# A change to a kernel

A Trainium2 kernel in raw Bass. Each change is traced through the code before it is run; then its result is given, and at the end why.

## The inputs

From the reference program:

~~~python
kernel_name = 'mk_macaron_d1_jaxref_r8_1f7a91'
~~~

The reference program's inputs, by name, type and shape:

~~~text
L0_attn_x: float32 [1, 2048, 128]
L0_attn_in_proj_w: float32 [128, 288]
L0_attn_conv_w: float32 [4, 1, 288]
L0_attn_conv_b: float32 [288]
L0_attn_theta: float32 [1, 1, 32, 4, 4]
L0_attn_decay_slopes: float32 [28]
L0_attn_anchor_slopes: float32 [4]
L0_attn_score_scale: float32 [32]
L0_attn_deriv_logits: float32 [3]
L0_attn_norm_scale: float32 [32]
L0_attn_W_re: float32 [16, 4]
L0_attn_W_im: float32 [16, 4]
L0_attn_out_proj_w: float32 [128, 128]
L0_ffn_gate_w: float32 [8, 128]
L0_ffn_gate_b: float32 [8]
L0_ffn_w1: float32 [8, 512, 128]
L0_ffn_b1: float32 [8, 512]
L0_ffn_w2: float32 [8, 128, 512]
L0_ffn_b2: float32 [8, 128]
~~~

## The kernel

This version passes the check below. Parts that the changes do not touch are left out, as marked.

~~~python
from contextlib import ExitStack
import numpy as np
import concourse.bass as bass
from concourse import mybir
F32 = mybir.dt.float32
BF16 = mybir.dt.bfloat16
I32 = mybir.dt.int32
ALU = mybir.AluOpType
ACT = mybir.ActivationFunctionType
AX = mybir.AxisListType
P = 128
L = 2048
D = 128
NT = L // P
GT = 4
NG = NT // GT
CH = GT * P
E = 8
HID = 512
HC = HID // P
NBLK = NT + E - 1
RING = 6
LEAD = 3
TURNS = (NBLK - LEAD) // RING
TAIL = LEAD + TURNS * RING
K = 32
H = D // K
M = 4
ACT_M = (2, 0, 0, 2)
A = 4
CK = 4
PAD = CK - 1
TOTAL = 2 * D + K
V_TILES = (3, 2, 3, 2)
EPS = 1e-5
ROUND = 12582912.0
ROUND_POS = 8388608.0
TWO_PI = float(np.nextafter(np.float32(2 * np.pi), np.float32(0)))
RSQRT_SEED = float(0x5F3759DF)
S_DIV = 1.0 / (2.0 * H * M)
class Steps:
    def __init__(self, engine, semaphore):
        self.engine, self.semaphore, self.count = engine, semaphore, 0
    def did(self, instruction):
        self.count += 1
        instruction.then_inc(self.semaphore, 1)
    def wait(self):
        self.engine.wait_ge(self.semaphore, self.count)
    def then(self, instruction):
        self.did(instruction)
        self.wait()
def build(nc, x, gate_w, gate_b, w1, b1, w2, b2, in_w, conv_w, conv_b, theta, score_par, deriv,
          norm_scale, w_reim, out_w, out):
    with ExitStack() as ctx:
        def sb(name, shape, dt=F32):
            return ctx.enter_context(nc.sbuf_tensor(name, shape, dt))
        def pb(name, shape=(P, 512), dt=F32):
            return ctx.enter_context(nc.psum_tensor(name, list(shape), dt))
        def sem(name):
            return ctx.enter_context(nc.semaphore(name))
        pairs = nc.dram_tensor("pairs", (L, 2 * D), F32, kind="Internal").ap()
        x1_rows = nc.dram_tensor("x1_rows", (L, D), F32, kind="Internal").ap()
# ... lines 63 to 82 left out
        before = sb("before", [P, P], BF16)
# ... lines 84 to 97 left out
        head_i = sb("head_i", [P, 1], I32)
        xr = sb("xr", [P, NT, D])
        xn = sb("xn", [P, NT, D])
        rows = sb("rows", [P, RING, 2, D])
        res = sb("res", [P, NBLK, D])
        st = sb("st", [P, NT, 6])
        ln = sb("ln", [P, 8, NT])
        lg = sb("lg", [P, E, NT])
        oh = sb("oh", [P, E, NT], BF16)
# ... lines 107 to 115 left out
        exp_i = sb("exp_i", [1, NBLK], I32)
        xT = sb("xT", [P, PAD + L])
        xsT = sb("xsT", [P, 2, P])
        w1_now = sb("w1_now", [P, 2, HID])
        hT = sb("hT", [P, 2, HID])
        zs = sb("zs", [P, PAD + CH])
        sx = sb("sx", [P, CH])
        pw = sx
        val = sb("val", [P, 2, CH])
        gate = sb("gate", [P, NG, CH])
        in_blk = val[:, :, :].rearrange("p i n -> p (i n)").bitcast(BF16)[:, 0:NT * 3 * NBLK].rearrange(
            "p (n i b) -> p n i b", i=3, b=NBLK)
        ub = sb("ub", [P, M, CH])
        vb = sb("vb", [P, M, CH])
        sn = res[:, 0:NT, :].rearrange("p n d -> p (n d)").rearrange("p (m t) -> p m t", m=M)
        cs = sb("cs", [P, 2, M, CH])
        pos = hT[:, 0, :]
        ga = sb("ga", [P, 2, CH])
        g_sb = w1_now[:, 1, :]
        den = sb("den", [P, CH])
        earlier = sb("earlier", [P, P])
        ygt = hT[:, 1, :]
        imb = sb("imb", [P, M, CH])
        num = sb("num", [P, 2 * M, CH])
        carry = sb("carry", [P, 2 * M, 1])
        sq = sb("sq", [P, 2 * M, CH])
        nw = sb("nw", [P, 3, P + 2 * GT])
        rs = rows[:, 0:2, :, :].rearrange("p r i (k h) -> p (r i) k h", h=H)
        ln1 = sb("ln1", [P, 5])
        p_t = pb("p_t")
        p_m = pb("p_m")
        p_a = pb("p_a")
        p_b = pb("p_b")
        p_c = pb("p_c")
        p_d = pb("p_d")
        p_y = pb("p_y")
        p_x = pb("p_x")
        in_slot = w1_now[:, :, :].rearrange("p i n -> p (i n)").bitcast(BF16).rearrange("p (s n) -> p s n", n=NT)
        INV = p_c[:, 0:2 * NBLK].rearrange("p (i b) -> p i b", b=NBLK)
        p_h = (p_a, p_b)
        p_xs, p_ys = (p_x, p_t), (p_y, p_m)
        p_hd = (p_y, p_x)
        p_turned = lambda q: (p_t, p_d, p_c, p_b)[q % NG] if q < 2 * NG or q == 3 * NG - 1 else p_t
        LOG = p_a[:, 0:P].rearrange("p (n e) -> p n e", e=E)
        RANK = p_m[:, P:2 * P].rearrange("p (e n) -> p e n", e=E)
        TOT = p_m[:, 2 * P:3 * P].rearrange("p (e n) -> p e n", e=E)
        BEFORE = p_m[:, 0:1]
        SQS = p_m[:, 3 * P:4 * P]
        s_x = [sem(f"s_x{g}") for g in range(NG)]
        s_small = sem("s_small")
        s_w1 = sem("s_w1")
        s_w2 = sem("s_w2")
        s_b = sem("s_b")
# ... lines 169 to 179 left out
        xn_ready = sem("xn_ready")
        xna_ready = sem("xna_ready")
        rstd_ready = sem("rstd_ready")
        xt_done = sem("xt_done")
        xT_ready = sem("xT_ready")
# ... lines 185 to 225 left out
        im_ready = sem("im_ready")
        re_ready = sem("re_ready")
        re_sums = sem("re_sums")
        im_sums = sem("im_sums")
        sums_ready = sem("sums_ready")
        before_done = sem("before_done")
        den_ready = sem("den_ready")
        den2_ready = sem("den2_ready")
        sq_ready = sem("sq_ready")
        w_done = sem("w_done")
        sq_done = sem("sq_done")
        rs_ready = sem("rs_ready")
        rsp_done = sem("rsp_done")
        yt_ready = sem("yt_ready")
        o_done = sem("o_done")
        dve_step = sem("dve_step")
        pool_step = sem("pool_step")
        act_step = sem("act_step")
        N_SMALL = 12 * 16
        def xn_waits(engine, q, n):
            f, g = divmod(q, NG)
            if f < 2:
                by_v = sum(V_TILES) * f + sum(V_TILES[:g])
                engine.wait_ge(xn_ready, by_v + min(n + 1, V_TILES[g]))
                if n >= V_TILES[g]:
                    engine.wait_ge(xna_ready, GT * q - by_v + n + 1 - V_TILES[g])
            elif g == NG - 2:
                engine.wait_ge(xn_ready, 2 * sum(V_TILES) + n + 1)
            else:
                engine.wait_ge(xna_ready, 2 * (NT - sum(V_TILES)) + GT * min(g, 2) + n + 1)
        block = ctx.enter_context(nc.Block())
        @block.sync
        def _(sp):
            x_v = x.rearrange("(n p) d -> p n d", p=P)
            x1_v = x1_rows.rearrange("(n p) d -> p n d", p=P)
            for g in range(NG):
                sp.dma_start(xr[:, GT * g:GT * (g + 1), :], x_v[:, GT * g:GT * (g + 1), :]).then_inc(s_x[g], 16)
            for dst, src in ((gw_sb[:, :], gate_w), (gb_sb[:, :], gate_b.broadcast_to([P, E])),
                             (inw_sb[:, :], in_w),
                             (cw_sb[:, :, :].rearrange("p a b -> p (a b)"), conv_w.broadcast_to([P, CK * 2 * D])),
                             (cbv_sb[:, 0:1], conv_b[:, 0:D].rearrange("a p -> p a")),
                             (cbv_sb[:, 1:2], conv_b[:, D:2 * D].rearrange("a p -> p a")),
                             (th_sb[:, :], theta), (sp_sb[:, :], score_par),
                             (dl_sb[:, :], deriv.broadcast_to([P, 3])),
                             (ns_sb[:, :, :], norm_scale), (wri_sb[:, :, :, :], w_reim),
                             (ow_sb[:, :], out_w)):
                sp.dma_start(dst, src).then_inc(s_small, 16)
            sp.dma_start(w1_sb[:, :, :], w1).then_inc(s_w1, 16)
            sp.dma_start(b1_sb[:, :, :], b1).then_inc(s_b, 16)
            sp.dma_start(b2_sb[:, :, :].rearrange("p e d -> p (e d)"), b2.broadcast_to([P, E * D])).then_inc(s_b, 16)
            def store_pairs(f):
                for g in range(NG):
                    t = slice(GT * g, GT * (g + 1))
                    if f == 0:
                        sp.wait_ge(s_x[g], 16)
                        xn_waits(sp, g, GT - 1)
                    else:
                        sp.wait_ge(x_ready, g + 1)
                        xn_waits(sp, 2 * NG + g, GT - 1)
                    sp.dma_start(pairs_v[:, t, 0, :], xn[:, t, :]).then_inc(s_pairs, 16)
                    sp.dma_start(pairs_v[:, t, 1, :], xr[:, t, :]).then_inc(s_pairs, 16)
            store_pairs(0)
            sp.dma_start(w2_sb[:, :, :, :], w2).then_inc(s_w2, 16)
            sp.wait_ge(s_scat, 16 * NBLK)
            for g in range(NG):
                t = slice(GT * g, GT * (g + 1))
                sp.dma_start(xr[:, t, :], x1_v[:, t, :]).then_inc(s_x1[g], 16)
            store_pairs(1)
        @block.gpsimd
        def _(pool):
# ... lines 296 to 350 left out
            def token_blocks(f):
                pool.wait_ge(slot_ready, f + 1)
                col = lambda ap: ap.rearrange("p (n a) -> p n a", a=1).broadcast_to([P, NT, NBLK])
                g_.tensor_tensor(in_blk[:, :, 0, :], in_blk[:, :, 2, :], col(tile_no[:, :]), ALU.mult).then_inc(in_blk_ready, 1)
                g_.tensor_scalar(in_blk[:, :, 1, :], in_blk[:, :, 2, :], tok_no[:, 0:1], 0.0, ALU.mult, ALU.add).then_inc(in_blk_ready, 1)
            def blocks(f):
                b0 = NBLK * f
                dst = (x1_rows, out)[f]
                def gather(b):
                    g_.indirect_dma_start(out=rows[:, b % RING, :, :].rearrange("p i d -> p (i d)"), out_offset=None, in_=pairs[:, :],
                                          in_offset=bass.IndirectOffsetOnAxis(ap=tok_i[:, b:b + 1], axis=0),
                                          bounds_check=L - 1, oob_is_err=False).then_inc(s_rows[b % RING], 16)
                def scatter(b):
                    pool.wait_ge(yb_ready, b + b0 + 1)
                    g_.indirect_dma_start(out=dst[:, :], out_offset=bass.IndirectOffsetOnAxis(ap=tok_i[:, b:b + 1], axis=0),
                                          in_=res[:, b, :], in_offset=None,
                                          bounds_check=L - 1, oob_is_err=False).then_inc(s_scat, 16)
                pool.wait_ge(tok_ready, f + 1)
                pool.wait_ge(s_pairs, 16 * 2 * NG * (f + 1))
                for b in range(RING):
                    gather(b)
                for b in range(NBLK):
                    scatter(b)
                    if b + RING < NBLK:
                        gather(b + RING)
            def phases(c):
                x_c = val[:, c % 2, :]
                pool.wait_ge(val_ready, c + 1)
                if c >= 1:
                    pool.wait_ge(r_ready, c)
                else:
                    pool.wait_ge(dmix_ready, 1)
                    pool.wait_ge(th_ready, 1)
                for m in range(M - ACT_M[c]):
                    g_.tensor_scalar(ub[:, m, :], x_c, th_sb[:, m:m + 1], 0.0, ALU.mult, ALU.add).then_inc(u_ready, 1)
                if c >= 2:
                    pool.wait_ge(g_ready, c - 1)
                ga_c = ga[:, c % 2, :]
                steps.then(g_.tensor_scalar(ga_c, x_c, dmix[:, 6:7], dmix[:, 4:5], ALU.mult, ALU.add))
                g_.tensor_tensor(ga_c, ga_c, x_c, ALU.mult).then_inc(poly_ready, 1)
            def imag(c):
                pool.wait_ge(g_ready, c + 1)
                pool.wait_ge(sin_ready, c + 1)
                if c >= 1:
                    pool.wait_ge(im_sums, M * c)
                g_.tensor_tensor(imb[:, :, :], sn[:, :, :],
                                 g_sb.rearrange("p (a n) -> p a n", a=1).broadcast_to([P, M, CH]), ALU.mult).then_inc(im_ready, 1)
            def add_squares(c):
                for i in (0, M):
                    pool.wait_ge(sq_ready, 2 * c + 1 + i // M)
                    steps.then(g_.tensor_tensor(sq[:, i:i + 2, :], sq[:, i:i + 2, :], sq[:, i + 2:i + 4, :], ALU.add))
                    g_.tensor_tensor(sq[:, i, :], sq[:, i, :], sq[:, i + 1, :], ALU.add).then_inc(sqs_ready, 1)
# ... lines 403 to 406 left out
            phases(0)
            phases(1)
            imag(0)
            phases(2)
            imag(1)
            for c in range(NG):
                add_squares(c)
                if c + 3 < NG:
                    phases(c + 3)
                if c + 2 < NG:
                    imag(c + 2)
            token_blocks(1)
            blocks(1)
            pool.wait_ge(s_scat, 16 * 2 * NBLK)
        @block.scalar
        def _(act):
            steps = Steps(act, act_step)
            def normalise(f):
                act.wait_ge(rstd_ready, f + 1)
                if f:
                    act.wait_ge(xt_done, NG)
                    act.wait_ge(s_pairs, 16 * 2 * NG)
                for g in range(NG):
                    for n in range(GT * g + V_TILES[g], GT * (g + 1)):
                        nc.scalar.activation(xn[:, n, :], xr[:, n, :], ACT.Identity, scale=ln[:, 6, n:n + 1],
                                             bias=ln[:, 3, n:n + 1]).then_inc(xna_ready, 1)
            def normalise_group(g, i):
                act.wait_ge(rstd_ready, 3 + min(g, 2))
                act.wait_ge(xt_done, 2 * NG)
                for n in range(GT):
                    a = GT * i + n
                    nc.scalar.activation(xn[:, GT * g + n, :], xr[:, GT * g + n, :], ACT.Identity, scale=nw[:, 1, P + a:P + a + 1],
                                         bias=ln[:, 3, a:a + 1]).then_inc(xna_ready, 1)
            def to_free(q):
                g = q % NG
                act.wait_ge(xt_done, q + 1)
                nc.scalar.copy(xT[:, PAD + CH * g:PAD + CH * (g + 1)], p_turned(q)[:, :]).then_inc(xT_ready, 1)
            normalise(0)
            to_free(0)
            to_free(1)
            act.wait_ge(pre_dve, 1)
            nc.scalar.activation(ln1[:, 1:2], ln1[:, 0:1], ACT.Exp, scale=-1.0).then_inc(pre_act, 1)
            act.wait_ge(pre_dve, 2)
            nc.scalar.activation(dl_sb[:, :], dl_sb[:, :], ACT.Exp).then_inc(pre_act, 1)
            to_free(2)
            to_free(3)
            act.wait_ge(pre_dve, 3)
            nc.scalar.activation(tw[:, :], pos[:, :], ACT.Exp, scale=ln1[:, 0:1]).then_inc(pre_act, 1)
            def blocks(f):
                b0 = NBLK * f
                def copy_x(b, r):
                    act.wait_ge(tx_done, b + b0 + 1)
                    if isinstance(b, int) and r + b0 >= 2:
                        act.wait_ge(h_done, b + b0 - 1)
                    nc.scalar.copy(xsT[:, r % 2, :], p_xs[r % 2][:, 0:P]).then_inc(xsT_ready, 1)
                def copy_w1(b, r):
                    e = act.value_load(exp_i[0:1, bass.ds(b, 1)], min_val=0, max_val=E - 1)
                    if isinstance(b, int) and r + b0 >= 2:
                        act.wait_ge(h_done, b + b0 - 1)
                    nc.scalar.copy(w1_now[:, r % 2, :], w1_sb[:, bass.ds(e, 1), :].rearrange("p a h -> p (a h)")).then_inc(w1_ready, 1)
                act.wait_ge(tok_ready, f + 1)
                if f == 0:
                    act.wait_ge(s_w1, 16)
                copy_w1(0, 0)
                copy_x(0, 0)
                copy_w1(1, 1)
                copy_x(1, 1)
                for b in range(LEAD):
                    copy_x(b + 2, b + 2)
                    copy_w1(b + 2, b + 2)
                with act.Fori(0, TURNS) as t:
                    for r in range(LEAD, LEAD + RING):
                        copy_x(t * RING + (r + 2), r + 2)
                        copy_w1(t * RING + (r + 2), r + 2)
            def values(c):
                act.wait_ge(zv_done, c + 1)
                if c >= 2:
                    act.wait_ge(poly_ready, c - 1)
                    act.wait_ge(ua_ready, sum(ACT_M[:c - 1]))
                nc.scalar.activation(val[:, c % 2, :], p_a[:, :], ACT.Identity, bias=cbv_sb[:, 0:1]).then_inc(val_ready, 1)
            def score_copy():
                act.wait_ge(s_done, 1)
                nc.scalar.copy(zs[:, 0:PAD], p_y[:, 0:PAD]).then_inc(zs_ready, 1)
                nc.scalar.copy(zs[:, PAD:PAD + CH], p_x[:, :]).then_inc(zs_ready, 1)
            def score_exp():
                act.wait_ge(sx_ready, 1)
                nc.scalar.activation(sx[:, :], sx[:, :], ACT.Exp).then_inc(ex_ready, 1)
            def gates(c):
                act.wait_ge(zg_done, c + 1)
                nc.scalar.activation(gate[:, c, :], p_b[:, :], ACT.Silu, bias=cbv_sb[:, 1:2]).then_inc(gate_ready, 1)
            def phases(c):
                if not ACT_M[c]:
                    return
                act.wait_ge(val_ready, c + 1)
                if c >= 1:
                    act.wait_ge(r_ready, c)
                act.wait_ge(th_ready, 1)
                for m in range(M - ACT_M[c], M):
                    nc.scalar.activation(ub[:, m, :], val[:, c % 2, :], ACT.Identity, scale=th_sb[:, m:m + 1]).then_inc(ua_ready, 1)
            def round_phase(c):
                act.wait_ge(u_ready, M * (c + 1) - sum(ACT_M[:c + 1]))
                act.wait_ge(ua_ready, sum(ACT_M[:c + 1]))
                if c >= 1:
                    act.wait_ge(sin_ready, c)
                nc.scalar.activation(vb[:, :, :], ub[:, :, :], ACT.Identity, bias=round_c[:, :]).then_inc(v_ready, 1)
            def trig(c):
                act.wait_ge(r_ready, c + 1)
                if c >= 2:
                    act.wait_ge(re_sums, M * (c - 1))
                nc.scalar.activation(cs[:, c % 2, :, :], vb[:, :, :], ACT.Abs).then_inc(abs_ready, 1)
                if c >= 1:
                    act.wait_ge(im_ready, c)
                nc.scalar.activation(sn[:, :, :], vb[:, :, :], ACT.Sin, scale=-TWO_PI).then_inc(sin_ready, 1)
                act.wait_ge(abs_ready, c + 1)
                nc.scalar.activation(cs[:, c % 2, :, :], cs[:, c % 2, :, :], ACT.Sin, scale=-TWO_PI, bias=half_pi[:, :]).then_inc(cos_ready, 1)
            def den_squares():
                act.wait_ge(den_ready, 1)
                nc.scalar.activation(den[:, :], den[:, :], ACT.Square, scale=float(np.sqrt(EPS / S_DIV))).then_inc(den2_ready, 1)
            def squares(c):
                if c >= 1:
                    act.wait_ge(sq_done, c)
                act.wait_ge(re_sums, M * (c + 1))
                nc.scalar.activation(sq[:, 0:M, :], num[:, 0:M, :], ACT.Square).then_inc(sq_ready, 1)
                act.wait_ge(im_sums, M * (c + 1))
                nc.scalar.activation(sq[:, M:2 * M, :], num[:, M:2 * M, :], ACT.Square).then_inc(sq_ready, 1)
            blocks(0)
            normalise(1)
            to_free(NG)
            to_free(NG + 1)
            values(0)
            score_copy()
            phases(0)
            round_phase(0)
            score_exp()
            values(1)
            gates(0)
            trig(0)
            phases(1)
            round_phase(1)
            den_squares()
            values(2)
            for c in range(NG):
                if c + 1 < NG:
                    trig(c + 1)
                if c + 3 < NG:
                    values(c + 3)
                if c + 2 < NG:
                    phases(c + 2)
                    round_phase(c + 2)
                if c + 1 < NG:
                    gates(c + 1)
                squares(c)
                if c in (2, 3):
                    normalise_group(c - 2, 0)
                    to_free(2 * NG + c - 2)
            normalise_group(NG - 1, 1)
            to_free(3 * NG - 2)
            to_free(3 * NG - 1)
            blocks(1)
        @block.tensor
        def _(pe):
            mm = nc.tensor.matmul
            pe.wait_ge(const_ready, 1)
            def keep_warm(n):
                ones = ones_b[:, :].rearrange("p (a n) -> p a n", a=1).broadcast_to([P, GT, P])
                for _ in range(n):
                    mm(p_b[:, :], ones_b[:, :], ones, start=True, stop=True)
            def turn(q):
                if 2 * NG < q < 3 * NG - 1:
                    pe.wait_ge(xT_ready, q - 2)
                for n in range(GT):
                    xn_waits(pe, q, n)
                    last = nc.tensor.transpose(p_turned(q)[:, P * n:P * (n + 1)], xn[:, GT * (q % NG) + n, :], ident[:, :])
                last.then_inc(xt_done, 1)
            def xT_wait(q):
                if NG + 2 <= q < 2 * NG:
                    pe.wait_ge(xTv_ready, q - NG - 1)
                else:
                    pe.wait_ge(xT_ready, q + 1 if q < 2 * NG else q - 1)
            def logits(q):
                g = q % NG
                xT_wait(q)
                if q >= 2 * NG:
                    pe.wait_ge(val_ready, NG)
                for n in range(GT * g, GT * (g + 1)):
                    last = mm(LOG[:, n, :], xT[:, PAD + P * n:PAD + P * (n + 1)], gw_sb[:, :], start=True, stop=True)
                last.then_inc(lg_done, 1)
            def ranks(f):
                pe.wait_ge(oh_ready, f + 1)
                oh_v = oh[:, :, :].rearrange("p e n -> p (e n)")
                mm(p_m[:, P:2 * P], before[:, :], oh_v, start=True, stop=True)
                mm(p_m[:, 2 * P:3 * P], ones_b[:, :], oh_v, start=True, stop=True).then_inc(rank_done, 1)
            def slot_tokens(f):
                pe.wait_ge(in_blk_ready, 2 * (f + 1))
                pe.wait_ge(in_slot_ready, f + 1)
                for n in range(NT):
                    last = mm(p_c[:, 0:2 * NBLK], in_slot[:, :, n], in_blk[:, n, 0:2, :].rearrange("p i b -> p (i b)"),
                              start=(n == 0), stop=(n == NT - 1))
                last.then_inc(inv_done, 1)
            def blocks(f):
                b0 = NBLK * f
                def turn_x(b, r, t=0):
                    gathers = f * ((NBLK - r % RING + RING - 1) // RING) + r // RING + 1
                    pe.wait_ge(s_rows[r % RING], t * 16 + 16 * gathers)
                    nc.tensor.transpose(p_xs[r % 2][:, 0:P], rows[:, r % RING, 0, :], ident[:, :]).then_inc(tx_done, 1)
                def expert(b):
                    return pe.value_load(exp_i[0:1, bass.ds(b, 1)], min_val=0, max_val=E - 1)
                def hidden(b, r):
                    pe.wait_ge(xsT_ready, b + b0 + 1)
                    pe.wait_ge(w1_ready, b + b0 + 1)
                    for j in range(HC):
                        last = mm(p_h[r % 2][:, P * j:P * (j + 1)], w1_now[:, r % 2, P * j:P * (j + 1)], xsT[:, r % 2, :], start=True, stop=True)
                    last.then_inc(h_done, 1)
                def expert_out(b, r, e):
                    pe.wait_ge(hT_ready, b + b0 + 1)
                    if r + b0 >= 2:
                        pe.wait_ge(yb_ready, b + b0 - 1)
                    for j in range(HC):
                        last = mm(p_ys[r % 2][:, 0:P], hT[:, r % 2, P * j:P * (j + 1)],
                                  w2_sb[:, bass.ds(e, 1), j, :].rearrange("p a d -> p (a d)"),
                                  start=(j == 0), stop=(j == HC - 1))
                    last.then_inc(y_done, 1)
                pe.wait_ge(ids_ready, f + 1)
                turn_x(0, 0)
                turn_x(1, 1)
                hidden(0, 0)
                pe.wait_ge(s_w2, 16)
                for b in range(LEAD):
                    e = expert(b)
                    turn_x(b + 2, b + 2)
                    hidden(b + 1, b + 1)
                    expert_out(b, b, e)
                with pe.Fori(0, TURNS) as t:
                    for r in range(LEAD, LEAD + RING):
                        e = expert(t * RING + r)
                        turn_x(t * RING + (r + 2), r + 2, t)
                        hidden(t * RING + (r + 1), r + 1)
                        expert_out(t * RING + r, r, e)
                for b in range(TAIL, NBLK):
                    if b + 1 < NBLK:
                        hidden(b + 1, b + 1)
                    expert_out(b, b, expert(b))
            def scores():
                for c in range(NG):
                    mm(p_x[K * c:K * (c + 1), :], inw_sb[:, 2 * D:TOTAL], xT[:, PAD + CH * c:PAD + CH * (c + 1)], start=True, stop=True)
                    last = mm(p_y[K * c:K * (c + 1), 0:PAD], inw_sb[:, 2 * D:TOTAL], xT[:, CH * c:CH * c + PAD], start=True, stop=True)
                last.then_inc(s_done, 1)
            def project_values(c):
                if c >= 1:
                    pe.wait_ge(val_ready, c)
                for j in range(CK):
                    last = mm(p_a[:, :], cw_sb[:, j, 0:D], xT[:, CH * c + j:CH * c + j + CH], start=(j == 0), stop=(j == CK - 1))
                last.then_inc(zv_done, 1)
            def project_gates(c):
                if c >= 1:
                    pe.wait_ge(gate_ready, c)
                for j in range(CK):
                    last = mm(p_b[:, :], cw_sb[:, j, D:2 * D], xT[:, CH * c + j:CH * c + j + CH], start=(j == 0), stop=(j == CK - 1))
                last.then_inc(zg_done, 1)
            def spread(dst, src):
                return nc.tensor.transpose(dst, src.rearrange("p k h -> p (k h)"), ident[:, :])
            def weights(c):
                pe.wait_ge(pw_ready, 1)
                if c >= 1:
                    pe.wait_ge(g_ready, c)
                rows_c = slice(K * c, K * (c + 1))
                mm(p_c[:, :], expand[rows_c, :], pw[rows_c, :], start=True, stop=True).then_inc(pwp_done, 1)
            def group_sums():
                pe.wait_ge(sums_ready, 1)
                mm(BEFORE, earlier[:, :], den[:, CH - 1:CH], start=True, stop=True).then_inc(before_done, 1)
            def square_sums(c):
                pe.wait_ge(den2_ready, 1)
                pe.wait_ge(sqs_ready, 2 * (c + 1))
                if c >= 1:
                    pe.wait_ge(rs_ready, c)
                for n in range(GT):
                    t, rows_c = slice(P * n, P * (n + 1)), slice(K * c, K * (c + 1))
                    mm(SQS[:, K * n:K * (n + 1)], sq[:, 0, t], head_mask[:, :], start=True, stop=False)
                    mm(SQS[:, K * n:K * (n + 1)], sq[:, M, t], head_mask[:, :], start=False, stop=False)
                    last = mm(SQS[:, K * n:K * (n + 1)], den[rows_c, t], ident[rows_c, rows_c], start=False, stop=True)
                last.then_inc(sq_done, 1)
            def spread_rs(c):
                pe.wait_ge(rs_ready, c + 1)
                if c >= 1:
                    pe.wait_ge(x_ready, c)
                for n in range(GT):
                    last = spread(p_d[:, P * n:P * (n + 1)], rs[:, n, :, :])
                last.then_inc(rsp_done, 1)
            def heads(c):
                if c >= 2:
                    pe.wait_ge(yt_ready, c - 1)
                else:
                    pe.wait_ge(zs_ready, 2)
                for i in range(2 * M):
# ... lines 701 to 708 left out
                last.then_inc(w_done, 1)
            def outputs(c):
                pe.wait_ge(yt_ready, c + 1)
                for n in range(GT):
                    last = mm(p_d[:, P * n:P * (n + 1)], ygt[:, P * n:P * (n + 1)], ow_sb[:, :], start=True, stop=True)
                last.then_inc(o_done, 1)
            pe.wait_ge(s_x[0], 16)
            keep_warm(18)
            for q in range(NG):
                turn(q)
            pe.wait_ge(s_small, N_SMALL)
            for q in range(NG):
                logits(q)
            ranks(0)
            keep_warm(20)
            slot_tokens(0)
            keep_warm(16)
            blocks(0)
            pe.wait_ge(s_x1[0], 16)
            keep_warm(24)
            turn(NG)
            turn(NG + 1)
            turn(NG + 2)
            turn(NG + 3)
            pe.wait_ge(wbd_ready, 2 * M)
            xT_wait(NG)
            project_values(0)
            xT_wait(NG + 1)
            xT_wait(2 * NG - 1)
            scores()
            project_values(1)
            project_gates(0)
            weights(0)
            project_values(2)
            group_sums()
            weights(1)
            project_gates(1)
            project_values(3)
            for c in range(NG + 1):
                if c == NG - 1:
                    keep_warm(12)
                    square_sums(c - 1)
                if c < NG:
                    heads(c)
                if c == NG - 1:
                    logits(2 * NG)
                if c == NG:
                    keep_warm(12)
                if c >= 1:
                    spread_rs(c - 1)
                if c + 2 < NG:
                    weights(c + 2)
                if c in (2, 3):
                    turn(2 * NG + c - 2)
                if c >= 1:
                    outputs(c - 1)
                if c + 2 < NG:
                    project_gates(c + 2)
                if c == NG - 1:
                    square_sums(NG - 1)
            logits(2 * NG + 1)
            keep_warm(18)
            turn(3 * NG - 2)
            turn(3 * NG - 1)
            logits(3 * NG - 2)
            logits(3 * NG - 1)
            ranks(1)
            keep_warm(10)
            slot_tokens(1)
            keep_warm(16)
            blocks(1)
        @block.vector
        def _(dve):
            steps = Steps(dve, dve_step)
            v = nc.vector
            ts, tt, stt = v.tensor_scalar, v.tensor_tensor, v.scalar_tensor_tensor
            def over(ap, n):
                return ap.rearrange("p (a m) -> p a m", a=1).broadcast_to([ap.shape[0], n, ap.shape[1]])
            def each(ap, n):
                return ap.rearrange("p (m a) -> p m a", a=1).broadcast_to([ap.shape[0], ap.shape[1], n])
            def rsqrt(y, a, t):
                steps.then(ts(y.bitcast(I32), a.bitcast(I32), -0.5, RSQRT_SEED, ALU.mult, ALU.add))
                for _ in range(3):
                    steps.then(stt(t, y, -0.5, y, ALU.mult, ALU.mult))
                    steps.then(tt(t, t, a, ALU.mult))
                    steps.then(stt(y, t, 1.5, y, ALU.add, ALU.mult))
            def row_stats(n0, nt, loads=None):
                for n in range(n0, n0 + nt):
                    if loads and n % GT == 0:
                        dve.wait_ge(loads[n // GT], 16)
                    steps.did(v.bn_stats(st[:, n, :], xr[:, n, :]))
            def moments(n0, nt, var):
                tiles, at = slice(0, nt), slice(n0, n0 + nt)
                steps.wait()
                steps.did(tt(ln[:, 0, tiles], st[:, at, 1], st[:, at, 4], ALU.subtract))
                steps.did(tt(ln[:, 1, tiles], st[:, at, 1], st[:, at, 4], ALU.add))
                steps.then(tt(ln[:, 2, tiles], st[:, at, 2], st[:, at, 5], ALU.add))
                steps.did(stt(ln[:, 3, tiles], ln[:, 0, tiles], 0.25, ln[:, 0, tiles], ALU.mult, ALU.mult))
                steps.did(ts(ln[:, 4, tiles], ln[:, 1, tiles], 0.5, None, ALU.mult))
                steps.then(ts(ln[:, 2, tiles], ln[:, 2, tiles], 1.0 / D, EPS, ALU.mult, ALU.add))
                steps.then(tt(var, ln[:, 2, tiles], ln[:, 3, tiles], ALU.add))
            def normalise(q, n0, rstd, ahead=0):
                tiles = range(V_TILES[q % NG] if q < 2 * NG else GT)
                for n in tiles:
                    ts(xn[:, n0 + n, :], xr[:, n0 + n, :], ln[:, 4, ahead + n:ahead + n + 1], rstd[:, ahead + n:ahead + n + 1],
                       ALU.subtract, ALU.mult).then_inc(xn_ready, 1)
            def norm(f):
                row_stats(0, NT, (s_x, s_x1)[f])
                moments(0, NT, ln[:, 5, :])
                rsqrt(ln[:, 6, :], ln[:, 5, :], ln[:, 7, :])
                stt(ln[:, 3, :], ln[:, 4, :], -1.0, ln[:, 6, :], ALU.mult, ALU.mult).then_inc(rstd_ready, 1)
                if f:
                    dve.wait_ge(xt_done, NG)
                    dve.wait_ge(s_pairs, 16 * 2 * NG)
                for g in range(NG):
                    normalise(NG * f + g, GT * g, ln[:, 6, :], GT * g)
            def route(f):
                dve.wait_ge(lg_done, NG * (f + 1))
# ... lines 827 to 843 left out
                steps.then(tt(re8[:, 2, :], re8[:, 1, :], re8[:, 0, :], ALU.subtract))
                steps.then(stt(rt[:, 0, :, :], each(re8[:, 2, :], NT), float(P), rt[:, 0, :, :], ALU.mult, ALU.add))
                steps.then(tt(rt[:, 0, :, :], rt[:, 0, :, :], oh[:, :, :], ALU.mult))
                steps.then(v.tensor_reduce(mx[:, :], rt[:, 0, :, :].rearrange("p e n -> p n e"), AX.X, ALU.add))
                steps.then(ts(slot_b[:, :], mx[:, :], 1.0 / P, 1.0 / (2 * P) - 0.5, ALU.mult, ALU.add))
                steps.then(ts(slot_b[:, :], slot_b[:, :], ROUND, ROUND, ALU.add, ALU.subtract))
                tt(in_blk[:, :, 2, :], each(slot_b[:, :], NBLK), over(blk_no[:, :], NT), ALU.is_equal).then_inc(slot_ready, 1)
                steps.then(stt(slot_s[:, :], slot_b[:, :], -float(P), mx[:, :], ALU.mult, ALU.add))
                if f == 0:
                    dve.wait_ge(wbd_ready, 2 * M)
                tt(in_slot, over(slot_s[:, :], P), slot_no[:, :, :], ALU.is_equal).then_inc(in_slot_ready, 1)
                steps.then(v.tensor_reduce(exp_f[:, :], cmp_b[:, :, :], AX.X, ALU.add))
                ts(exp_i[:, :], exp_f[:, :], float(E - 1), None, ALU.min).then_inc(ids_ready, 1)
                dve.wait_ge(inv_done, f + 1)
                steps.then(stt(inv[:, 0, :], INV[:, 0, :], 0.0, no_tok[:, :], ALU.is_equal, ALU.mult))
                steps.then(stt(inv[:, 0, :], INV[:, 0, :], float(P), inv[:, 0, :], ALU.mult, ALU.add))
                stt(tok_i[:, :], inv[:, 0, :], -float(P), INV[:, 1, :], ALU.add, ALU.add).then_inc(tok_ready, 1)
                dve.wait_ge(ids_ready, f + 1)
                dve.wait_ge(tok_ready, f + 1)
            def blocks(f):
                b0 = NBLK * f
                def relu(b, r):
                    e = dve.value_load(exp_i[0:1, bass.ds(b, 1)], min_val=0, max_val=E - 1)
                    dve.wait_ge(h_done, b + b0 + 1)
                    if isinstance(b, int) and r + b0 >= 2:
                        dve.wait_ge(y_done, b + b0 - 1)
                    for j in range(HC):
                        last = ts(hT[:, r % 2, P * j:P * (j + 1)], p_h[r % 2][:, P * j:P * (j + 1)],
                                  b1_sb[:, bass.ds(e, 1), j], 0.0, ALU.add, ALU.max)
                    last.then_inc(hT_ready, 1)
                    return e
                def add_x(b, r, e):
                    tt(rows[:, r % RING, 1, :], rows[:, r % RING, 1, :],
                       b2_sb[:, bass.ds(e, 1), :].rearrange("p a d -> p (a d)"), ALU.add).then_inc(xb_ready, 1)
                def sums(b, r):
                    dve.wait_ge(y_done, b + b0 + 1)
                    dve.wait_ge(xb_ready, b + b0 + 1)
                    stt(res[:, bass.ds(b, 1), :].rearrange("p a d -> p (a d)"), p_ys[r % 2][:, 0:P], 0.5,
                        rows[:, r % RING, 1, :], ALU.mult, ALU.add).then_inc(yb_ready, 1)
                if f == 0:
                    dve.wait_ge(s_b, 32)
                    dve.wait_ge(b2_ready, 1)
                add_x(0, 0, relu(0, 0))
                for b in range(LEAD):
                    add_x(b + 1, b + 1, relu(b + 1, b + 1))
                    sums(b, b)
                with dve.Fori(0, TURNS) as t:
                    for r in range(LEAD, LEAD + RING):
                        e = relu(t * RING + (r + 1), r + 1)
                        add_x(t * RING + (r + 1), r + 1, e)
                        sums(t * RING + r, r)
                for b in range(TAIL, NBLK):
                    if b + 1 < NBLK:
                        add_x(b + 1, b + 1, relu(b + 1, b + 1))
                    sums(b, b)
            def prelude():
                dve.wait_ge(s_small, N_SMALL)
                dve.wait_ge(pos_ready, NG)
                slope = sp_sb[:, CK + 2:CK + 3]
                ts(ln1[:, 0:1].bitcast(I32), slope.bitcast(I32), 0x7FFFFFFF, None, ALU.bitwise_and).then_inc(pre_dve, 1)
                steps.then(v.tensor_reduce(dmix[:, 0:1], dl_sb[:, :], AX.X, ALU.max))
                ts(dl_sb[:, :], dl_sb[:, :], dmix[:, 0:1], None, ALU.subtract).then_inc(pre_dve, 1)
                steps.then(ts(head_i[:, :], head_i[:, :], K - 1, None, ALU.bitwise_and))
                steps.then(ts(anchor[:, 0:1], head_i[:, :], float(K - A), None, ALU.is_ge))
                steps.did(ts(anchor[:, 1:2], anchor[:, 0:1], 2.0, -1.0, ALU.mult, ALU.add))
                steps.then(ts(anchor[:, 2:3], anchor[:, 0:1], -float(L - 1), float(L - 1), ALU.mult, ALU.add))
                steps.did(ts(pos[:, :], pos[:, :], anchor[:, 1:2], anchor[:, 2:3], ALU.mult, ALU.add))
                dve.wait_ge(pre_act, 1)
                steps.then(ts(ln1[:, 2:3], ln1[:, 1:2], 2.0, None, ALU.add))
                steps.then(v.reciprocal(ln1[:, 2:3], ln1[:, 2:3]))
                steps.then(tt(ln1[:, 1:2], ln1[:, 1:2], ln1[:, 2:3], ALU.mult))
                steps.then(tt(ln1[:, 2:3], ln1[:, 1:2], ln1[:, 1:2], ALU.mult))
                steps.then(ts(ln1[:, 3:4], ln1[:, 2:3], 1.0 / 15, None, ALU.mult))
                for n in range(13, 1, -2):
                    steps.then(stt(ln1[:, 3:4], ln1[:, 3:4], 1.0 / n, ln1[:, 2:3], ALU.add, ALU.mult))
                steps.then(stt(ln1[:, 3:4], ln1[:, 3:4], 1.0, ln1[:, 1:2], ALU.add, ALU.mult))
                steps.then(ts(ln1[:, 4:5], slope, 0.0, None, ALU.max))
                stt(ln1[:, 0:1], ln1[:, 3:4], -2.0, ln1[:, 4:5], ALU.mult, ALU.subtract).then_inc(pre_dve, 1)
                dve.wait_ge(pre_act, 2)
                steps.then(v.tensor_reduce(dmix[:, 1:2], dl_sb[:, :], AX.X, ALU.add))
                steps.then(v.reciprocal(dmix[:, 2:3], dmix[:, 1:2]))
                steps.then(ts(dmix[:, 3:6], dl_sb[:, :], dmix[:, 2:3], None, ALU.mult))
                ts(dmix[:, 6:7], dmix[:, 5:6], -1.0, None, ALU.mult).then_inc(dmix_ready, 1)
                dve.wait_ge(dmix_ready, 1)
            def score_weights():
                tap = lambda j: sp_sb[:, j:j + 1]
                dve.wait_ge(zs_ready, 2)
                steps.then(ts(sx[:, :], zs[:, PAD:PAD + CH], tap(CK - 1), sp_sb[:, CK:CK + 1], ALU.mult, ALU.add))
                for j in range(CK - 1):
                    steps.then(stt(sx[:, :], zs[:, j:j + CH], tap(j), sx[:, :], ALU.mult, ALU.add))
                steps.then(ts(sx[:, :], sx[:, :], sp_sb[:, CK + 1:CK + 2], -20.0, ALU.mult, ALU.max))
                ts(sx[:, :], sx[:, :], 20.0, None, ALU.min).then_inc(sx_ready, 1)
            def time_weights():
                dve.wait_ge(ex_ready, 1)
                dve.wait_ge(pre_act, 3)
                tt(pw[:, :], sx[:, :], tw[:, :], ALU.mult).then_inc(pw_ready, 1)
            def reduce_phase(c):
                dve.wait_ge(v_ready, c + 1)
                stt(vb[:, :, :], vb[:, :, :], ROUND, ub[:, :, :], ALU.subtract, ALU.subtract).then_inc(r_ready, 1)
            def envelope(c):
                dve.wait_ge(poly_ready, c + 1)
                dve.wait_ge(pwp_done, c + 1)
                if c >= 1:
                    dve.wait_ge(im_ready, c)
                stt(g_sb, ga[:, c % 2, :], dmix[:, 3:4], p_c[:, :], ALU.add, ALU.mult).then_inc(g_ready, 1)
            def den_sums():
                v.tensor_tensor_scan(den[:, :], pw[:, :], pw[:, :], 0.0, ALU.add, ALU.bypass).then_inc(sums_ready, 1)
                dve.wait_ge(before_done, 1)
                ts(den[:, :], den[:, :], BEFORE, 1e-4, ALU.add, ALU.max).then_inc(den_ready, 1)
            def real(c):
                dve.wait_ge(cos_ready, c + 1)
                dve.wait_ge(g_ready, c + 1)
                tt(cs[:, c % 2, :, :], cs[:, c % 2, :, :], over(g_sb, M), ALU.mult).then_inc(re_ready, 1)
            def running_sums(c):
                dve.wait_ge(re_ready, c + 1)
                if c >= 1:
                    dve.wait_ge(sq_ready, 2 * c)
                    dve.wait_ge(w_done, c)
                for m in range(M):
                    v.tensor_tensor_scan(num[:, m, :], cs[:, c % 2, m, :], cs[:, c % 2, m, :], carry[:, m, :], ALU.add, ALU.bypass).then_inc(re_sums, 1)
                dve.wait_ge(im_ready, c + 1)
                for m in range(M):
                    v.tensor_tensor_scan(num[:, M + m, :], imb[:, m, :], imb[:, m, :], carry[:, M + m, :], ALU.add, ALU.bypass).then_inc(im_sums, 1)
                dve.wait_ge(re_sums, M * (c + 1))
                dve.wait_ge(im_sums, M * (c + 1))
                steps.then(v.tensor_copy(carry[:, 0:2 * M, :], num[:, 0:2 * M, CH - 1:CH]))
            def attend(c):
                dve.wait_ge(o_done, c + 1)
                t = slice(GT * c, GT * (c + 1))
                tt(xr[:, t, :], xr[:, t, :], p_d[:, :].rearrange("p (n d) -> p n d", d=D), ALU.add).then_inc(x_ready, 1)
                dve.wait_ge(x_ready, c + 1)
                row_stats(GT * c, GT)
            def tail(c_rs, groups):
                nt = GT * len(groups)
                if groups:
                    moments(GT * groups[0], nt, nw[:, 0, P:P + nt])
                if c_rs is not None:
                    dve.wait_ge(sq_done, c_rs + 1)
                    steps.then(ts(nw[:, 0, 0:P], SQS, S_DIV, None, ALU.mult))
                used = slice(P if c_rs is None else 0, P + nt)
                rsqrt(nw[:, 1, used], nw[:, 0, used], nw[:, 2, used])
                if c_rs is not None:
                    if c_rs >= 1:
                        dve.wait_ge(rsp_done, c_rs)
                    v.tensor_copy(rs[:, :, :, :].rearrange("p n k h -> p (n k) h"), each(nw[:, 1, 0:P], H)).then_inc(rs_ready, 1)
                if groups:
                    stt(ln[:, 3, 0:nt], ln[:, 4, 0:nt], -1.0, nw[:, 1, P:P + nt], ALU.mult, ALU.mult).then_inc(rstd_ready, 1)
                if len(groups) > 1:
                    dve.wait_ge(xt_done, 2 * NG)
                    normalise(2 * NG + groups[0], GT * groups[0], nw[:, 1, P:P + nt])
            def gated(c):
                dve.wait_ge(w_done, c + 1)
                dve.wait_ge(gate_ready, c + 1)
                if c >= 1:
                    dve.wait_ge(o_done, c)
                steps.then(tt(ygt, gate[:, c, :], p_hd[c % 2][:, :], ALU.mult))
                dve.wait_ge(rsp_done, c + 1)
                tt(ygt, ygt, p_d[:, :], ALU.mult).then_inc(yt_ready, 1)
            norm(0)
            prelude()
            route(0)
            blocks(0)
            norm(1)
            for g in (2, 3):
                dve.wait_ge(xt_done, NG + g + 1)
                v.tensor_copy(xT[:, PAD + CH * g:PAD + CH * (g + 1)], p_turned(NG + g)[:, :]).then_inc(xTv_ready, 1)
            score_weights()
            reduce_phase(0)
            time_weights()
            envelope(0)
            den_sums()
            real(0)
            reduce_phase(1)
            for c in range(NG + 2):
                if c < NG:
                    running_sums(c)
                if c + 1 < NG:
                    envelope(c + 1)
                    real(c + 1)
                if c >= 2:
                    attend(c - 2)
                if c >= 1:
                    tail(c - 1 if c <= NG else None, {2: [0], 3: [1], NG + 1: [NG - 2, NG - 1]}.get(c, []))
                if c + 2 < NG:
                    reduce_phase(c + 2)
                if 1 <= c <= NG:
                    gated(c - 1)
            route(1)
            blocks(1)
def kernel(**inputs):
    import concourse.bacc as _bacc
    from concourse.bass_utils import run_bass_kernel_spmd as _run
    a = {k.removeprefix("L0_"): np.asarray(v) for k, v in inputs.items()}
    wri = np.stack([a["attn_W_re"].reshape(H, M, H), a["attn_W_im"].reshape(H, M, H)], axis=1)
    slopes = np.concatenate([a["attn_decay_slopes"], a["attn_anchor_slopes"]])
    ns = a["attn_norm_scale"].reshape(2, H, M).transpose(1, 0, 2)
    heads = np.concatenate([a["attn_conv_w"].reshape(CK, TOTAL)[:, 2 * D:], a["attn_conv_b"][None, 2 * D:],
                            a["attn_score_scale"][None], slopes[None]]).T
    arrays = {
        "x": a["attn_x"].reshape(L, D),
        "gate_w": a["ffn_gate_w"].T,
        "gate_b": a["ffn_gate_b"].reshape(1, E),
        "w1": a["ffn_w1"].transpose(2, 0, 1),
        "b1": a["ffn_b1"].reshape(E, HC, P).transpose(2, 0, 1),
        "w2": a["ffn_w2"].reshape(E, D, HC, P).transpose(3, 0, 2, 1),
        "b2": a["ffn_b2"].reshape(1, E * D),
        "in_w": a["attn_in_proj_w"],
        "conv_w": a["attn_conv_w"].reshape(CK, TOTAL)[:, :2 * D].reshape(1, CK * 2 * D),
        "conv_b": a["attn_conv_b"].reshape(1, TOTAL),
# ... lines 1053 to 1061 left out
    args = [nc.dram_tensor(f"in_{k}", v.shape, mybir.dt.from_np(v.dtype), kind="ExternalInput").ap()
            for k, v in arrays.items()]
    out = nc.dram_tensor("out_x", (L, D), F32, kind="ExternalOutput").ap()
# ... lines 1065 to 1068 left out
~~~

## The check

Each version is built for the chip and then run in the instruction-level simulator with its race detector on. The run must end, and the outputs must be finite and agree with the reference within bounds. A version can fail by a data race, a semaphore race, a deadlock, NaN or inf, wrong values, a read of memory that it has not written, or a refusal by the build. The simulator fills memory that was never written with NaN and refuses most reads of bytes that still belong to an earlier tile. The race detector takes semaphore waits and drains, with what follows from them, as order. Queue order serves between TensorE's matmuls and transposes, except in the row-tile case below; on another engine it does not order a compute instruction's write after an earlier compute instruction's read, whatever the distance. It also counts as data races, when nothing orders them, two engines on one PSUM bank and 32-partition quadrant, reads included; two matmuls from different row tiles of one tiling mode into one bank and quadrant; and two Pool instructions in which different Q7 cores both read or both write the same 16 partitions, the cores being counted from each operand's start partition. A wait on an engine's compute instruction covers its earlier compute instructions. Most reads of SBUF or PSUM bytes last written under another tensor's name are refused, padding included.

## Change 1, to the kernel above

~~~diff
--- before.py
+++ after.py
@@ -139,7 +139,7 @@
         num = sb("num", [P, 2 * M, CH])
         carry = sb("carry", [P, 2 * M, 1])
         sq = sb("sq", [P, 2 * M, CH])
-        nw = sb("nw", [P, 3, P + 2 * GT])
+        nw = sb("nw", [P, 3, P + GT])
         rs = rows[:, 0:2, :, :].rearrange("p r i (k h) -> p (r i) k h", h=H)
         ln1 = sb("ln1", [P, 5])
         p_t = pb("p_t")
@@ -249,10 +249,10 @@
                 engine.wait_ge(xn_ready, by_v + min(n + 1, V_TILES[g]))
                 if n >= V_TILES[g]:
                     engine.wait_ge(xna_ready, GT * q - by_v + n + 1 - V_TILES[g])
-            elif g == NG - 2:
+            elif g == NG - 1:
                 engine.wait_ge(xn_ready, 2 * sum(V_TILES) + n + 1)
             else:
-                engine.wait_ge(xna_ready, 2 * (NT - sum(V_TILES)) + GT * min(g, 2) + n + 1)
+                engine.wait_ge(xna_ready, 2 * (NT - sum(V_TILES)) + GT * g + n + 1)
         block = ctx.enter_context(nc.Block())
         @block.sync
         def _(sp):
@@ -430,13 +430,12 @@
                     for n in range(GT * g + V_TILES[g], GT * (g + 1)):
                         nc.scalar.activation(xn[:, n, :], xr[:, n, :], ACT.Identity, scale=ln[:, 6, n:n + 1],
                                              bias=ln[:, 3, n:n + 1]).then_inc(xna_ready, 1)
-            def normalise_group(g, i):
-                act.wait_ge(rstd_ready, 3 + min(g, 2))
+            def normalise_group(g):
+                act.wait_ge(rstd_ready, 3 + g)
                 act.wait_ge(xt_done, 2 * NG)
                 for n in range(GT):
-                    a = GT * i + n
-                    nc.scalar.activation(xn[:, GT * g + n, :], xr[:, GT * g + n, :], ACT.Identity, scale=nw[:, 1, P + a:P + a + 1],
-                                         bias=ln[:, 3, a:a + 1]).then_inc(xna_ready, 1)
+                    nc.scalar.activation(xn[:, GT * g + n, :], xr[:, GT * g + n, :], ACT.Identity, scale=nw[:, 1, P + n:P + n + 1],
+                                         bias=ln[:, 3, n:n + 1]).then_inc(xna_ready, 1)
             def to_free(q):
                 g = q % NG
                 act.wait_ge(xt_done, q + 1)
@@ -533,13 +532,13 @@
             normalise(1)
             to_free(NG)
             to_free(NG + 1)
+            score_copy()
             values(0)
-            score_copy()
             phases(0)
+            score_exp()
             round_phase(0)
-            score_exp()
+            gates(0)
             values(1)
-            gates(0)
             trig(0)
             phases(1)
             round_phase(1)
@@ -557,9 +556,9 @@
                     gates(c + 1)
                 squares(c)
                 if c in (2, 3):
-                    normalise_group(c - 2, 0)
+                    normalise_group(c - 2)
                     to_free(2 * NG + c - 2)
-            normalise_group(NG - 1, 1)
+            normalise_group(NG - 2)
             to_free(3 * NG - 2)
             to_free(3 * NG - 1)
             blocks(1)
@@ -732,12 +731,12 @@
             turn(NG + 3)
             pe.wait_ge(wbd_ready, 2 * M)
             xT_wait(NG)
-            project_values(0)
             xT_wait(NG + 1)
             xT_wait(2 * NG - 1)
             scores()
+            project_values(0)
+            project_gates(0)
             project_values(1)
-            project_gates(0)
             weights(0)
             project_values(2)
             group_sums()
@@ -758,7 +757,7 @@
                     spread_rs(c - 1)
                 if c + 2 < NG:
                     weights(c + 2)
-                if c in (2, 3):
+                if 2 <= c < NG:
                     turn(2 * NG + c - 2)
                 if c >= 1:
                     outputs(c - 1)
@@ -767,10 +766,11 @@
                 if c == NG - 1:
                     square_sums(NG - 1)
             logits(2 * NG + 1)
-            keep_warm(18)
             turn(3 * NG - 2)
+            keep_warm(4)
+            logits(3 * NG - 2)
+            keep_warm(14)
             turn(3 * NG - 1)
-            logits(3 * NG - 2)
             logits(3 * NG - 1)
             ranks(1)
             keep_warm(10)
@@ -973,24 +973,25 @@
                 tt(xr[:, t, :], xr[:, t, :], p_d[:, :].rearrange("p (n d) -> p n d", d=D), ALU.add).then_inc(x_ready, 1)
                 dve.wait_ge(x_ready, c + 1)
                 row_stats(GT * c, GT)
-            def tail(c_rs, groups):
-                nt = GT * len(groups)
-                if groups:
-                    moments(GT * groups[0], nt, nw[:, 0, P:P + nt])
+            def tail(c_rs, c_ln):
+                if c_ln is not None:
+                    if c_rs is None:
+                        dve.wait_ge(xna_ready, 2 * (NT - sum(V_TILES)) + GT * (NG - 1))
+                    moments(GT * c_ln, GT, nw[:, 0, P:P + GT])
                 if c_rs is not None:
                     dve.wait_ge(sq_done, c_rs + 1)
                     steps.then(ts(nw[:, 0, 0:P], SQS, S_DIV, None, ALU.mult))
-                used = slice(P if c_rs is None else 0, P + nt)
+                used = slice(P if c_rs is None else 0, P if c_ln is None else P + GT)
                 rsqrt(nw[:, 1, used], nw[:, 0, used], nw[:, 2, used])
                 if c_rs is not None:
                     if c_rs >= 1:
                         dve.wait_ge(rsp_done, c_rs)
                     v.tensor_copy(rs[:, :, :, :].rearrange("p n k h -> p (n k) h"), each(nw[:, 1, 0:P], H)).then_inc(rs_ready, 1)
-                if groups:
-                    stt(ln[:, 3, 0:nt], ln[:, 4, 0:nt], -1.0, nw[:, 1, P:P + nt], ALU.mult, ALU.mult).then_inc(rstd_ready, 1)
-                if len(groups) > 1:
+                if c_ln is not None and c_rs is not None:
+                    stt(ln[:, 3, 0:GT], ln[:, 4, 0:GT], -1.0, nw[:, 1, P:P + GT], ALU.mult, ALU.mult).then_inc(rstd_ready, 1)
+                elif c_ln is not None:
                     dve.wait_ge(xt_done, 2 * NG)
-                    normalise(2 * NG + groups[0], GT * groups[0], nw[:, 1, P:P + nt])
+                    normalise(2 * NG + c_ln, GT * c_ln, nw[:, 1, P:P + GT])
             def gated(c):
                 dve.wait_ge(w_done, c + 1)
                 dve.wait_ge(gate_ready, c + 1)
@@ -1008,8 +1009,8 @@
                 dve.wait_ge(xt_done, NG + g + 1)
                 v.tensor_copy(xT[:, PAD + CH * g:PAD + CH * (g + 1)], p_turned(NG + g)[:, :]).then_inc(xTv_ready, 1)
             score_weights()
+            time_weights()
             reduce_phase(0)
-            time_weights()
             envelope(0)
             den_sums()
             real(0)
@@ -1023,7 +1024,7 @@
                 if c >= 2:
                     attend(c - 2)
                 if c >= 1:
-                    tail(c - 1 if c <= NG else None, {2: [0], 3: [1], NG + 1: [NG - 2, NG - 1]}.get(c, []))
+                    tail(c - 1 if c <= NG else None, c - 2 if c >= 2 else None)
                 if c + 2 < NG:
                     reduce_phase(c + 2)
                 if 1 <= c <= NG:
~~~

### Trace

1. Hunks in order.
 - `nw` shrinks from `P + 2 * GT` to `P + GT` columns (136 to 132).
 - `xn_waits`, q >= 8: group 3 now waits on `xn_ready`, and groups 0 to 2 on `xna_ready` at `12 + GT * g + n + 1`.
 - `normalise_group(g)` loses its second index; it waits on `rstd_ready` 3 + g and reads `nw` columns P to P + 3 and `ln` columns 0 to 3.
 - ACT prologue: `score_copy` moves before `values(0)`, `score_exp` before `round_phase(0)`, `gates(0)` before `values(1)`.
 - ACT end: `normalise_group(NG - 2)` replaces `normalise_group(NG - 1, 1)`.
 - PE prologue: `scores()` and then `project_values(0)`, `project_gates(0)`, `project_values(1)`; banks p_x, p_y, p_a, p_b.
 - PE loop: `2 <= c < NG` replaces `c in (2, 3)`.
 - PE end: `logits(10)` comes before `turn(11)`, with `keep_warm` split 4 + 14.
 - `tail(c_rs, c_ln)`: one group a call, plus a new DVE wait on `xna_ready`.
 - DVE: `time_weights` before `reduce_phase(0)`; the call to `tail` changes.

2. `nw` width. The uses are `nw[:, 0, P:P + GT]`, `nw[:, 1, P + n:P + n + 1]` with n up to 3, and `used` ending at P + GT = 132. All are inside 132. In bytes the tensor only shrinks.

3. Do the `xn_waits` counts match the producers? NT = 16 and sum(V_TILES) = 10. DVE gives `xn_ready` 10 + 10, then 4 from `normalise(2 * NG + 3, 12, ...)`, ending at 24. ACT gives `xna_ready` 6 + 6, then 4 for each of groups 0, 1 and 2, ending at 24. Group 0 waits 13 to 16, group 1 17 to 20, group 2 21 to 24. Group 3 waits `xn_ready` 21 to 24. Each value is reached by exactly the instruction that writes that tile, since each semaphore has one incrementing engine. SP's `store_pairs(1)` uses n = 3: 16, 20, 24 and `xn_ready` 24. These agree.

4. `rstd_ready`: `norm(0)` makes 1 and `norm(1)` 2. Tail calls: c=1 (0, None), c=2 (1, 0), c=3 (2, 1), c=4 (3, 2), c=5 (None, 3). The `stt(ln[:, 3, ...])` runs when both arguments are set, so c=2, 3, 4 give 3, 4, 5. `normalise_group` of 0, 1, 2 waits 3, 4, 5. At c=5 the `elif` takes the DVE `normalise`, which needs no `ln[:, 3]` negated mean. Matched.

5. The single set of `ln`/`nw` columns is now reused for every group. Can `moments` for the next group overwrite what ACT still reads?
 - c=3, group 1, against `normalise_group(0)`: `attend(1)` waits `o_done` 2. PE `outputs(1)` stands in PE trip 2 after `turn(8)`, whose waits reach `xna_ready` 16. Ordered.
 - c=4, group 2, against `normalise_group(1)`: `attend(2)` waits `o_done` 3. `outputs(2)` follows `turn(9)` in PE trip 3, whose waits reach `xna_ready` 20. Ordered.
 - c=5, group 3, against `normalise_group(2)`: `turn(10)` comes after `outputs(3)`, so `o_done` 4 does not cover it. The new `dve.wait_ge(xna_ready, 2 * (NT - sum(V_TILES)) + GT * (NG - 1))` is 12 + 12 = 24, the last ACT tile of group 2, and stands before `moments`. That line closes the suspicion.

6. Is there a DVE hazard with itself? The `stt` at c=4 reads `ln[:, 4]` and `nw[:, 1, P:]`. `gated(3)` follows with a `steps.then`, whose wait covers it, before c=5 writes. `moments` begins with `steps.wait()`, which covers `row_stats`. In `normalise(11)`, `ln[:, 4]` was followed by waited `steps.then` calls, and the `nw[:, 1]` result by the waited end of `rsqrt`. The `tensor_copy` into `rs`, which reads `nw[:, 1, 0:P]`, also precedes waited steps in the next trip.

7. Does the new DVE wait close a cycle? `xna_ready` 24 needs ACT `normalise_group(2)`, which needs `rstd_ready` 5 (DVE c=4, already issued), `xt_done` 8, and ACT's earlier `to_free(9)`, hence `turn(9)` in PE trip 3. `turn(9)` needs `xna_ready` 20 and `xT_ready` 7, hence `rstd_ready` 4 from DVE c=3. At DVE c=3 `sq_done` 3 comes from `square_sums(2)`, at the start of PE trip 3, before `turn(9)`. DVE c=4 needs `o_done` 3 and `sq_done` 4, both in PE trip 3. Nothing there waits on DVE c=5.

8. xn overwrite at c=5: DVE writes tiles 12 to 15 after `xt_done` 8, so `turn(7)` has read them. `store_pairs(0)` was covered by `s_pairs` 128 in `norm(1)`. ACT's group 2 write has its own `xt_done` 8 wait. ACT reads `xr` tiles 8 to 11 while `attend(3)` writes tiles 12 to 15: different bytes.

9. PE prologue banks. `scores` writes p_x and p_y. Their last block readers, ACT `copy_x` and DVE `sums`, precede `normalise(1)` on those engines, and `turn(4)` waits on both engines' `norm(1)` products. The xT chunks need `xT_ready` 6 and `xTv_ready` 2; `xT_wait(NG + 1)` gives 6 and `xT_wait(2 * NG - 1)` gives 7 - 4 - 1 = 2, before `scores`. `project_gates(0)` writes p_b, which `turn(7)` filled and DVE copied out as `xTv_ready` 2: covered. p_a was last read by DVE relu in the blocks: covered too.

10. Prologue progress.
 - ACT: `score_copy` needs `s_done`; `values(0)` needs `zv_done` 1, which PE issues with no wait on ACT; `phases(0)` needs `val_ready` and `th_ready`.
 - `score_exp` needs `sx_ready`: DVE `score_weights` needs only `zs_ready` 2. DVE `time_weights` waits `ex_ready`, then `reduce_phase(0)` waits `v_ready` from the following `round_phase(0)`.
 - `gates(0)` needs `zg_done` 1: `project_gates(0)` stands before `project_values(1)` and has no wait. `values(1)` needs `zv_done` 2, which needs `val_ready` 1 only. `trig(0)` needs `r_ready` 1.
 - PE `weights(0)` needs `pw_ready`; `project_values(2)` needs `val_ready` 2; `group_sums` then lets DVE finish `den_sums`. No circle.
 - The producer of `th_ready` is in left-out Pool lines; `phases(0)` still follows `score_copy` and `values(0)` as before.

11. sx order: the last `ts` leads through `sx_ready` to the ACT Exp, then `ex_ready` to the DVE product. `den_sums` reads `pw` after `envelope(0)` waited `pwp_done` 1, which followed `pw_ready`. The read after write is ordered by that chain.

12. PE end. `2 <= c < NG` is c = 2, 3: same trips. `turn(10)` writes p_t after `xT_ready` 8, the copy of q=9. `logits(10)` waits `xT_ready` 9, `to_free(10)`, which needs only `xt_done` 11. Both `keep_warm` runs write p_b; `gates(3)` read it on ACT before `normalise_group(0)`, and `turn(8)` waited on that. `turn(11)` then writes p_b in PE order, `to_free(11)` reads it, and the later `keep_warm(10)` follows `logits(11)`, which waits `xT_ready` 10. `lg_done` still reaches 8.

13. Weighing: every re-indexed count matches, and no cycle or uncovered reuse appears. The riskiest access is `moments` for group 3 writing `ln[:, 3, 0:4]` and `rsqrt` writing `nw[:, 1, P:]` while ACT may still read group 2's values; the `xna_ready` 24 wait closes it. Some Pool setup is left out. The forecast is a pass.

Verdict before the run: it passes the check (chance of passing: 91 in 100).

### Result

The version passed the check.

## Why change 1 passed

A near version failed with a data race:

~~~text
RaceCondition: Single-core race (core 0)
WRITE(ln) without proper synchronization with prior op READ(ln) which is Activation instruction #121, but this WRITE is only synchronized with Activation instructions through #116.
Prior Instruction I-1016 : ACT Activation out=[dt.float32@xn_set+1408:[[2048, 128], [1, 128]]] in=[dt.float32@xr_set+1408:[[2048, 128], [1, 128]], dt.float32@ln_set+51:[[128, 128], [1, 1]], dt.float32@nw_set+263:[[396, 128], [1, 1]], 0] func=ActivationFunctionType.Identity  update:S[xna_ready]++1
[cut]
~~~

From that version to this one:

~~~diff
--- before.py
+++ after.py
@@ -976,4 +976,6 @@
             def tail(c_rs, c_ln):
                 if c_ln is not None:
+                    if c_rs is None:
+                        dve.wait_ge(xna_ready, 2 * (NT - sum(V_TILES)) + GT * (NG - 1))
                     moments(GT * c_ln, GT, nw[:, 0, P:P + GT])
                 if c_rs is not None:
~~~

The riskiest point is the trip at c = 5, where `tail(None, 3)` recomputes group 3's moments in the same `ln` columns 0 to 3, and its rsqrt in the same `nw` columns, that ACT's `normalise_group(2)` reads as `bias=ln[:, 3, n:n + 1]` and `scale=nw[:, 1, P + n:P + n + 1]`. Before the change, groups 2 and 3 shared one set of moments in separate columns, so this reuse did not exist.

The line that keeps it right is `dve.wait_ge(xna_ready, 2 * (NT - sum(V_TILES)) + GT * (NG - 1))`: 12 + 12 = 24, the last ACT tile of group 2.

The near version lacks only that wait and its `if c_rs is None:`. Its message names a read at `xr_set+1408`, which is tile 11 (11 × 128); `ln_set+51`, which is `ln[:, 3, 3]` (48 + 3); and `nw_set+263`, which is `nw[:, 1, P + 3]` (132 + 131). That is the last instruction of `normalise_group(2)`, #121. The writing instruction is not named; it is likely the `stt(ln[:, 3, tiles], ...)` in `moments`.

The deciding rule comes from the check: a write must be ordered after another engine's earlier read by a wait. `attend(3)` waits on `o_done` 4, but `outputs(3)` precedes `turn(10)`, so it covers ACT only through group 1, likely #116.

On a chip. No chip run of this version is shown, and a pass in the simulator leaves that open.

The trace in hindsight. The forecast was right. Step 5 decided it: it walked the three reuses, showed that `o_done` 3 covers group 1 while "`o_done` 4 does not cover" group 2, and closed the last with the wait for 24. The near version's message confirms that gap at tile 11, and step 7 rightly checked that the wait adds no cycle.

Step 10 rested on left-out Pool lines for the producer of `th_ready`. The pass settles in the simulator that the reordered prologue runs to the end and that the moved p_b and p_x writes are ordered.

To carry over. When separate per-group columns are folded into one set reused each trip, check for every trip, the last included, that the overwriting engine waits for the other engine's last read of the previous group. A completion that covered earlier trips may be issued before the last reader's work.
